# A change to a kernel

A Trainium2 kernel in raw Bass. Each change is traced through the code before it is run; then its result is given, and at the end why.

## The inputs

The reference program's inputs, by name, type and shape:

~~~text
L0_attn_a_x: float32 [4, 512, 128]
L0_attn_a_Wk: float32 [64, 128]
L0_attn_a_Wv: float32 [64, 128]
L0_attn_a_Wq: float32 [64, 128]
L0_attn_a_fast_alpha: float32 []
L0_attn_a_slow_alpha: float32 []
L0_attn_a_nm_w1: float32 [128, 64]
L0_attn_a_nm_b1: float32 [128]
L0_attn_a_nm_w2: float32 [64, 128]
L0_attn_a_nm_b2: float32 [64]
L0_attn_a_ir_w1: float32 [64, 128]
L0_attn_a_ir_b1: float32 [64]
L0_attn_a_ir_w2: float32 [1, 64]
L0_attn_a_ir_b2: float32 [1]
L0_attn_a_pw: float32 [3, 128]
L0_attn_a_Wo: float32 [128, 64]
L0_attn_a_norm_w: float32 [64]
L0_attn_b_wq: float32 [128, 1024]
L0_attn_b_wk: float32 [128, 1024]
L0_attn_b_wv: float32 [128, 1024]
L0_attn_b_wo: float32 [1024, 128]
L0_attn_b_proj: float32 [64, 64]
L0_attn_b_w1: float32 [128, 512]
L0_attn_b_b1: float32 [512]
L0_attn_b_w2: float32 [512, 128]
L0_attn_b_b2: float32 [128]
L0_attn_b_g1: float32 [128]
L0_attn_b_beta1: float32 [128]
L0_attn_b_g2: float32 [128]
L0_attn_b_beta2: float32 [128]
L0_ffn_w_gate: float32 [352, 128]
L0_ffn_w_up: float32 [352, 128]
L0_ffn_w_down: float32 [128, 352]
~~~

## The kernel

This version passes the check below. Parts that the changes do not touch are left out, as marked.

~~~python
import math
from contextlib import ExitStack
import numpy as np
import concourse.bass as bass
from concourse import mybir
F32 = mybir.dt.float32
I32 = mybir.dt.int32
ALU = mybir.AluOpType
ACT = mybir.ActivationFunctionType
AX = mybir.AxisListType.X
B, S, D = 4, 512, 128
P = 128
NT = S // P
NQ = 2
TT = NQ * NT
HB = P // 2
DS = 64
NF = 352
NBLK = 16
NH, DH = 16, 64
NP = NH // 2
DV = DH + 1
FF = 512
NJ = FF // P
LEVELS = 6
YSTEP = 4
LAG = 3
GATE = 0.1
LN_DECAY = math.log(1.0 - GATE)
SURPRISE = math.log(0.7 / 0.3)
PACKS = {
# ... lines 32 to 38 left out
def ap_of(x):
    return bass.AP(tensor=x.tensor, offset=x.offset, ap=[list(d) for d in x.ap])
def spread(x, axis, n):
    dims = [list(d) for d in x.ap]
    return bass.AP(tensor=x.tensor, offset=x.offset, ap=dims[:axis] + [[0, n]] + dims[axis:])
class Chain:
    def __init__(self, eng, sem):
        self.eng, self.sem, self.n = eng, sem, 0
    def __call__(self, ins):
        self.n += 1
        ins.then_inc(self.sem, 1)
        self.eng.wait_ge(self.sem, self.n)
def build_program(nc, x_in, pack, gate_up, alphas, out):
    ctx = ExitStack()
    with ctx:
        def sb(name, shape):
            return ctx.enter_context(nc.sbuf_tensor(name, shape, F32))
        def sem(name):
            return ctx.enter_context(nc.semaphore(name))
# ... lines 58 to 74 left out
        scal = sb("scal", [P, 6])
# ... lines 76 to 78 left out
        acol = sb("acol", [P, 2])
        kdcol = sb("kdcol", [P, 2])
        arow = pows[0:DS, :, P:2 * P]
        zscr = nc.dram_tensor("zscr", (2, P, 2, 2 * P), F32, kind="Internal").ap()
        X = sb("X", [P, TT, D])
        XB = sb("XB", [P, TT, D])
        Y = sb("Y", [P, TT, D])
        YT = sb("YT", [P, TT * P])
# ... lines 87 to 92 left out
        kqv = sb("kqv", [P, TT, 3 * DS + 3])
        kqk = sb("kqk", [P, TT, 3, DS])
        ss = sb("ss", [P, 2 * TT])
        rn = sb("rn", [P, 2 * TT])
        gn = sb("gn", [P, TT * P])
        gi = sb("gi", [DS, TT * P])
        ug = sb("ug", [P, TT])
        nu = sb("nu", [P, TT, DS])
        pmax = sb("pmax", [P, TT])
        pexp = sb("pexp", [P, TT, 3])
        psm = sb("psm", [P, TT, 3])
        kT = sb("kT", [DS, TT, 3, P])
        qTs = sb("qTs", [DS, TT, 2, P])
        R = sb("R", [P, TT, 2, P])
        LAT = sb("LAT", [P, TT, 4, P])
        LXc = sb("LXc", [P, TT, 2, P])
        LTb = sb("LTb", [P, TT, 2, P])
        LBD = sb("LBD", [P, TT, 2, P])
        kd = sb("kd", [P, 2, TT, DS])
        St = sb("St", [DS, NQ, NT + 1, 2, DS])
        W = sb("W", [P, TT, 2, DS])
        pf = sb("pf", [P, TT, 2, DS])
        qk = sb("qk", [P, TT])
        coef = sb("coef", [P, TT, 4])
        o = sb("o", [P, TT, DS])
        t64 = sb("t64", [P, TT, DS])
        u64 = sb("u64", [P, TT, DS])
        u2 = sb("u2", [P, TT])
        u2g = sb("u2g", [P, TT])
        nus = sb("nus", [P, TT, DS])
        nbias = sb("nbias", [P, TT])
        drow = sb("drow", [1, TT * P])
        nrow = sb("nrow", [1, TT, DS])
        gT = kT[:].rearrange("p n m k -> p (n m k)")[:, 0:TT * 2 * P].rearrange("p (n m k) -> p n m k", m=2, k=P)
        onT = gi[:]
        mdec = LBD[:].rearrange("p n m k -> p (n m k)")[:, 0:TT * P].rearrange("p (n k) -> p n k", k=P)
        flatX = LXc[:].rearrange("p n m k -> p (n m k)")
        flatT = LTb[:].rearrange("p n m k -> p (n m k)")
        gu_nat = flatX[0:88, 0:8 * P].rearrange("p (g k) -> p g k", k=P)
        gu_q = flatT[0:88, 0:8 * P].rearrange("p (g k) -> p g k", k=P)
        wdn_q = flatT[:, 8 * P:8 * P + NF]
        flatL = LAT[:].rearrange("p n m k -> p (n m k)")
        flatR = R[:].rearrange("p n m k -> p (n m k)")
        sg = flatL[:, 0:4 * NF].rearrange("p (a k) -> p a k", a=4)
        su = flatL[:, 4 * NF:8 * NF].rearrange("p (a k) -> p a k", a=4)
        hh = flatR[:, 0:4 * NF].rearrange("p (a k) -> p a k", a=2)
        hq = flatT[:, 0:4 * NF].rearrange("p (a k) -> p a k", a=2)
        hn = flatX[:, 0:4 * NF].rearrange("p (a k) -> p a k", a=2)
        hr = kqk[:].rearrange("p n m k -> p (n m k)")[:, 0:4 * NF].rearrange("p (a k) -> p a k", a=2)
        hqT = sb("hqT", [P, 2, 3 * P])
        hs = {n: sb(f"hs_{n}", [P, 4, 2 * NF // NBLK]) for n in ("max", "sc", "rc")}
        qa = big[:].rearrange("p n k -> p (n k)")
        qb_ = big2[:].rearrange("p n k -> p (n k)")
        qm = LBD[:].rearrange("p n m k -> p (n m k)")[:, 0:TT * P]
        qs = {n: sb(f"qs_{n}", [P, 64]) for n in ("max", "sc", "rc")}
        rq, rk, eq, ek = (flatX[:, j * S:(j + 1) * S] for j in range(4))
        flatA = flatL
        QT = flatA[:, 0:2 * S].rearrange("p (a k) -> p a k", a=2)
        KTp = flatA[:, 2 * S:4 * S].rearrange("p (a k) -> p a k", a=2)
        G = flatA.rearrange("p (q j k) -> p q j k", q=NQ, j=NJ)
        KN = flatT[:, 0:2 * S].rearrange("p (a k) -> p a k", a=2)
        AT = flatT[:, 2 * S:4 * S].rearrange("p (a c m k) -> p a c m k", a=2, c=NT, m=2)
        SC = R[:].rearrange("p (a c) m k -> p a c m k", a=2)
        VV = sb("VV", [P, 2, NT, 2, DV])
        KVs = big[:].rearrange("p n k -> p (n k)")[:, 0:12 * DV].rearrange("p (a c k) -> p a c k", a=2, c=3)
        den = sb("den", [P, 2, 4])
        rden = sb("rden", [P, 2, 4])
        ATT = gn[:, 0:S]
        PS = ctx.enter_context(nc.psum_tensor("PS", [P, 8, 512], F32))
        def bank(k):
            return PS[:, k, :]
        s_pack = {k: sem(f"s_pack_{k}") for k in PACKS}
        s_gu, s_al = sem("s_gu"), sem("s_al")
# ... lines 166 to 185 left out
        def end_turn(eng, name):
            eng.sem_inc(done, 1)
            eng.wait_ge(go[name], 1)
            eng.sem_clear(go[name])
        ident, tri = w["ident"], w["tri"]
        NS = NQ * NP
        def seq(x, q):
            return x[:, q * NT:(q + 1) * NT]
        @block.sync
        def _(sp):
            for j in range(2):
                sp.dma_start(pows[:, j, P + 1:P + 2], alphas[j].to_broadcast([P, 1]), allow_slow_non_contiguous=True).then_inc(s_al, 16)
            sp.dma_start(packed["a"][:], pack["a"]).then_inc(s_pack["a"], 16)
            sp.dma_start(packed["m"][:], pack["m"]).then_inc(s_pack["m"], 16)
            sp.dma_start(packed["s"][:], pack["s"]).then_inc(s_pack["s"], 16)
            for j in range(2):
                sp.dma_start(gu_nat[:, 4 * j:4 * j + 4, :], gate_up[j].rearrange("(g r) k -> r g k", r=88)).then_inc(s_gu, 16)
            sp.dma_start(packed["f"][:], pack["f"]).then_inc(s_pack["f"], 16)
            sp.dma_start(packed["b"][:], pack["b"]).then_inc(s_pack["b"], 16)
            sp.wait_ge(s_setd, 2)
            sp.dma_start(zscr[0], pows[:]).then_inc(s_scr, 16)
            sp.dma_start(zscr[1], bpows[:]).then_inc(s_scr, 16)
            sp.wait_ge(s_scr, 32)
            def z(scaled, j, offset, dims):
                return bass.AP(tensor=zscr.tensor, offset=(scaled * P * 2 + j) * 2 * P + offset, ap=dims)
            pitch = 4 * P - 1
            for j in range(2):
                for r in range(2):
                    sp.dma_start(decay_t[:, 2 * j + r, :], z(1, j, P - 1, [[pitch, P], [1, P]])).then_inc(s_dec, 16)
                sp.dma_start(acol[:, j:j + 1], z(0, j, P, [[1, P], [1, 1]]), allow_slow_non_contiguous=True).then_inc(s_dec, 16)
                sp.dma_start(kdcol[:, j:j + 1], z(1, j, 2 * P - 1, [[pitch, P], [1, 1]]), allow_slow_non_contiguous=True).then_inc(s_dec, 16)
            def turns(t):
                return t.rearrange("(a b) s d -> a b s d", b=NQ)
            with sp.Fori(0, B // NQ) as i:
                one = turns(x_in)[bass.ds(i, 1)].rearrange("a b (c p) d -> p (a b c) d", p=P)
                sp.dma_start(X[:], one).then_inc(e["x_in"], 16)
                sp.wait_ge(e["x_ready"], 2 * NQ)
                to = turns(out)[bass.ds(i, 1)].rearrange("a b (c p) d -> p (a b c) d", p=P)
                sp.dma_start(to, X[:]).then_inc(e["x_out"], 16)
                sp.wait_ge(e["x_out"], 16)
                sp.wait_ge(done, len(go))
                sp.sem_clear(range(first, last + 1))
                sp.sem_clear(done)
                for g in go.values():
                    sp.sem_inc(g, 1)
        def quantise(eng, step, src, dst, rows):
            n = src.shape[-1]
            nb = n // NBLK
# ... lines 234 to 246 left out
        def in_blocks(x):
            return x.rearrange("p (b k) -> p b k", k=NBLK)
        NG = TT // 2
        @block.vector
        def _(v):
# ... lines 252 to 264 left out
            chain0(v.tensor_scalar(scal[:, 2:4], scal[:, 0:2], -1.0, 1.0, ALU.mult, ALU.add))
            v.tensor_copy(scal[:, 4:6], a2k[:, :, 0]).then_inc(s_setd, 1)
            for j in range(2):
                ins = v.tensor_scalar(bpows[:, j, :], pows[:, j, :], scal[:, 2 + j:3 + j], None, ALU.mult)
# ... lines 269 to 278 left out
            v.wait_ge(s_pack["s"], 16)
            v.tensor_tensor(decay_d[:], decay_t[:, 0:4:2, :], spread(w["diag"], 1, 2), ALU.mult).then_inc(s_setd, 1)
            v.wait_ge(s_setp, 3)
            v.tensor_copy(wq_p, PS[:, 4:6, :].rearrange("p a n -> p (a n)")).then_inc(s_qkw, 1)
# ... lines 283 to 286 left out
            with v.Fori(0, B // NQ) as _i:
# ... lines 288 to 316 left out
                step(v.tensor_reduce(pmax[:], pw, AX, ALU.max))
                v.tensor_tensor(pexp[:], pw, spread(pmax[:], 2, 3), ALU.subtract).then_inc(e["pw_ready"], 1)
                v.wait_ge(e["kq_rn"], 1)
                step(v.tensor_tensor(kqk[:, :, 0:2, :], kq, spread(rn[:].rearrange("p (c s) -> p c s", s=2), 3, DS), ALU.mult))
                for q in range(NQ):
# ... lines 322 to 324 left out
                    step(v.tensor_tensor(seq(nu, q), bk[:, 0:NT * DS].rearrange("p (c k) -> p c k", k=DS), spread(w["nmb2"], 1, NT), ALU.add))
                v.tensor_tensor(kqk[:, :, 2, :], kqk[:, :, 0, :], spread(ug[:], 2, DS), ALU.mult).then_inc(e["gates_ready"], 1)
                for n in range(TT):
                    v.wait_ge(e["kk_psum"], n + 1)
                    kk = bank(n).rearrange("p (m k) -> p m k", m=4)
                    v.tensor_tensor(LAT[:, n], kk, decay_t[:], ALU.mult)
# ... lines 331 to 335 left out
                for k in range(LEVELS):
                    for n in range(TT):
# ... lines 338 to 344 left out
                        if k < LEVELS - 1:
                            for h in range(2):
                                ins = v.tensor_tensor(LBD[:, n, :, h * HB:(h + 1) * HB], pr[:, :, 0:HB],
                                                      w["diag"][:, h * HB:(h + 1) * HB].unsqueeze(1).to_broadcast([P, 2, HB]), ALU.mult)
                        ins.then_inc(e["lv_dve"], 1)
                for n in range(TT):
                    v.wait_ge(e["lv_dve"], (LEVELS - 1) * TT + n + 1)
                    for h in range(2):
                        ins = v.tensor_tensor(LBD[:, n, :, h * HB:(h + 1) * HB], LXc[:, n, :, HB:P],
                                              w["diag"][:, h * HB:(h + 1) * HB].unsqueeze(1).to_broadcast([P, 2, HB]), ALU.mult)
                    ins.then_inc(e["bd_ready"], 1)
                for n in range(TT):
                    v.wait_ge(e["r1_psum"], n + 1)
                    v.tensor_copy(R[:, n], bank(n)[:, 0:2 * P].rearrange("p (m k) -> p m k", m=2)).then_inc(e["r1_ready"], 1)
                for n in range(TT):
                    v.wait_ge(e["zx_psum"], n + 1)
                    v.wait_ge(e["r1_ready"], n + 1)
                    v.tensor_tensor(R[HB:P, n], R[HB:P, n], bank(n)[HB:P, 0:2 * P].rearrange("p (m k) -> p m k", m=2),
                                    ALU.subtract).then_inc(e["r_ready"], 1)
                step(v.tensor_tensor(t64[:], kqk[:, :, 0, :], kqk[:, :, 1, :], ALU.mult))
                step(v.tensor_reduce(qk[:], t64[:], AX, ALU.add))
                v.wait_ge(e["pexp_ready"], 1)
                step(v.tensor_reduce(pmax[:], psm[:], AX, ALU.add))
                step(v.reciprocal(pmax[:], pmax[:]))
                step(v.tensor_tensor(psm[:], psm[:], spread(pmax[:], 2, 3), ALU.mult))
                v.tensor_tensor(coef[:, :, 0:2], psm[:, :, 0:2], spread(scal[:, 0:2], 1, TT), ALU.mult)
                step(v.tensor_tensor(coef[:, :, 2:4], psm[:, :, 0:2], spread(scal[:, 2:4], 1, TT), ALU.mult))
                step(v.tensor_tensor(coef[:, :, 2:4], coef[:, :, 2:4], spread(qk[:], 2, 2), ALU.mult))
                for c in range(NT):
                    for q in range(NQ):
                        i, n = c * NQ + q, q * NT + c
                        v.wait_ge(e["w_psum"], i + 1)
                        v.wait_ge(e["r_ready"], n + 1)
                        v.tensor_tensor(W[:, n], R[:, n, :, 0:DS], bank(4 + q)[:, c * P:(c + 1) * P].rearrange("p (m k) -> p m k", m=2),
                                        ALU.subtract).then_inc(e["w_ready"], 1)
                    if c < NT - 1:
                        for q in range(NQ):
                            i = c * NQ + q
                            v.wait_ge(e["s_psum"], i + 1)
                            if c:
                                v.wait_ge(e["s_ready"], i - NQ + 1)
                            for m in range(2):
                                ins = v.scalar_tensor_tensor(St[:, q, c + 1, m, :], St[:, q, c, m, :], scal[0:DS, 4 + m:5 + m],
                                                             bank(6 + q)[0:DS, c * P + m * DS:c * P + (m + 1) * DS], ALU.mult, ALU.add)
                            ins.then_inc(e["s_ready"], 1)
                v.wait_ge(e["pf_ready"], NQ)
                step(v.tensor_tensor(t64[:], pf[:, :, 0, :], pf[:, :, 1, :], ALU.add))
                step(v.scalar_tensor_tensor(t64[:], t64[:], -0.5, kqv[:, :, 2 * DS:3 * DS], ALU.mult, ALU.add))
                step(v.tensor_tensor(t64[:], t64[:], t64[:], ALU.mult))
                step(v.tensor_reduce(u2[:], t64[:], AX, ALU.add))
                v.tensor_scalar(u2[:], u2[:], 1.0 / (1.0 + 1e-6), SURPRISE, ALU.mult, ALU.is_gt).then_inc(e["u2_ready"], 1)
                v.wait_ge(e["u2_ready"], 1)
                step(v.tensor_scalar(u2g[:], u2[:], GATE, None, ALU.mult))
                v.tensor_tensor(nus[:], nu[:], spread(u2g[:], 2, DS), ALU.mult).then_inc(e["nus_ready"], 1)
                for q in range(NQ):
                    v.wait_ge(e["mexp_ready"], q + 1)
                    v.tensor_tensor(seq(mdec, q), seq(mdec, q), spread(tri, 1, NT), ALU.mult).then_inc(e["mdec_ready"], 1)
                b4 = big[:].rearrange("p c (m k) -> p c m k", m=2)
                b5 = big2[:].rearrange("p c (m k) -> p c m k", m=2)
# ... lines 404 to 416 left out
                v.wait_ge(e["rms_rstd"], 1)
                v.tensor_tensor(o[:], o[:], spread(st["rstd"][:], 2, DS), ALU.mult).then_inc(e["on_ready"], 1)
                for q in range(NQ):
                    v.wait_ge(e["oa_psum"], q + 1)
                    v.tensor_tensor(seq(X, q), seq(X, q), bank(5 + q).rearrange("p (c k) -> p c k", k=D), ALU.add).then_inc(e["x1_ready"], 1)
                v.wait_ge(e["x1_ready"], NQ)
                def ffn(turn):
                    for q in range(NQ):
                        step(layernorm(q, X, Y))
                        flat = seq(Y, q).rearrange("p c k -> p (c k)")
                        quantise(v, step, flat, flat, P).then_inc(e["y_ready"], 1)
                        v.wait_ge(e["y_ready"], ((1, 4)[turn]) * NQ + q + 1)
                    def scales(g):
                        n, r = turn * NG + g, (turn * NG + g) % 4
                        v.wait_ge(e["h_ready"], n + 1)
                        if n >= 4:
                            v.wait_ge(e["hq_ready"], n - 3)
                        step(v.tensor_reduce(hs["max"][:, r], in_blocks(hh[:, n % 2]), AX, ALU.max, apply_absolute_value=True))
                        step(v.tensor_scalar(hs["sc"][:, r], hs["max"][:, r], 1.0 / 6.0, 1e-12, ALU.mult, ALU.max))
                        v.reciprocal(hs["rc"][:, r], hs["sc"][:, r]).then_inc(e["rc_ready"], 1)
                    def to_grid(g):
                        n = turn * NG + g
                        a, m, b_ = hn[:, n % 2], qm[:, 0:2 * NF], qb_[:, 0:2 * NF]
                        v.wait_ge(e["hn_ready"], n + 1)
                        step(v.tensor_scalar(m.bitcast(I32), a.bitcast(I32), 0x7F800000, None, ALU.bitwise_and))
                        step(v.tensor_scalar(m, m, 1.0, 1.5 * 2 ** 22, ALU.max, ALU.mult))
                        step(v.scalar_tensor_tensor(b_, a, 1.0 - 2.0 ** -24, m, ALU.mult, ALU.add))
                        if n >= 2:
                            v.wait_ge(e["hq_ready"], n - 1)
                        v.tensor_tensor(hr[:, n % 2], b_, m, ALU.subtract).then_inc(e["hr_ready"], 1)
                        v.wait_ge(e["hr_ready"], n + 1)
# ... lines 448 to 455 left out
                def down_sum(turn, q):
                    v.wait_ge(e["hqT_used"], turn * TT + (q + 1) * NT)
                    v.tensor_tensor(seq(X, q), seq(X, q), bank(7 * (1 - q)).rearrange("p (c k) -> p c k", k=D), ALU.add).then_inc(e["x_ready"], 1)
                ffn(0)
                def attention_input(q):
                    step(layernorm(q, X, XB))
                    layernorm(q, XB, Y, w["g1"], w["be1"]).then_inc(e["y_ready"], 1)
                def phi(p):
                    for bk, ex, to, n in ((bank(2), ek, KTp, "k"), (bank(1), eq, QT, "q")):
                        v.wait_ge(e[n + "exp_ready"], p + 1)
                        if p >= 2:
                            v.wait_ge(e["o_psum"], 2 * (p - 1))
                        v.scalar_tensor_tensor(to[:, p % 2], bk, 0.0, ex, ALU.max, ALU.add).then_inc(e[n + "_ready"], 1)
                def attended(q):
                    v.wait_ge(e["wo_done"], (q + 1) * NP)
                    v.tensor_tensor(seq(XB, q), seq(XB, q), bank(7).rearrange("p (c k) -> p c k", k=D), ALU.add).then_inc(e["att_ready"], 1)
                def mlp_input(q):
                    v.wait_ge(e["att_ready"], q + 1)
                    layernorm(q, XB, Y, w["g2"], w["be2"]).then_inc(e["y_ready"], 1)
                attention_input(0)
                phi(0)
                for p in range(NS):
                    for h in range(2):
                        v.wait_ge(e["sc_psum"], 2 * p + h + 1)
                        sc = bank(5 + h).rearrange("p (c k) -> p c k", k=P)
                        v.tensor_tensor(SC[:, p % 2, :, h, :], sc, spread(tri, 1, NT), ALU.mult).then_inc(e["sc_ready"], 1)
                    v.wait_ge(e["kv_psum"], p + 1)
                    kv = bank(0)[:, 0:3 * 2 * DV].rearrange("p (c k) -> p c k", c=3)
                    if p >= 2:
                        v.wait_ge(e["o_psum"], 2 * (p - 1))
                    v.tensor_tensor(KVs[:, p % 2], kv, spread(w["bd"], 1, 3), ALU.mult).then_inc(e["kvm_ready"], 1)
                    if p < NS - 1:
                        phi(p + 1)
                    for h in range(2):
# ... lines 490 to 497 left out
                        v.tensor_tensor(AT[:, p % 2, 2 * h:2 * h + 2].rearrange("p c m k -> p (c m) k"), oh[:, :, 0:DH],
                                        spread(rden[:, h], 2, DH), ALU.mult).then_inc(e["at_ready"], 1)
                    if p == 1:
                        attention_input(1)
# ... lines 502 to 511 left out
                    v.tensor_tensor(seq(X, q), seq(X, q), bank(q).rearrange("p (c k) -> p c k", k=D), ALU.add).then_inc(e["x3_ready"], 1)
                v.wait_ge(e["x3_ready"], NQ)
                ffn(1)
                end_turn(v, "vector")
        @block.gpsimd
        def _(g):
            g.memset(mhalf[:], -0.5).then_inc(s_mhalf, 1)
            g.wait_ge(s_mhalf, 1)
            g.wait_ge(s_ones, 1)
            g.wait_ge(s_dec, 16 * 8)
            g.wait_ge(s_pack["a"], 16)
            with g.Fori(0, B // NQ) as _i:
                def rstd(n):
                    g.wait_ge(e["ln_var"], n)
                    if n > 1:
                        g.wait_ge(e["ln_rstd"], n - 1)
                    q = (n - 1) % NQ if n not in (5, 6, 7, 8) else (n - 5) // 2
                    g.tensor_tensor(seq(st["rstd"], q), seq(st["var"], q), mhalf[:, 0:NT], ALU.pow).then_inc(e["ln_rstd"], 1)
                rstd(1)
                rstd(2)
                g.wait_ge(e["kq_ss"], 1)
                g.tensor_tensor(rn[:], ss[:], mhalf[:], ALU.pow).then_inc(e["kq_rn"], 1)
                g.memset(St[:, :, 0, :, :], 0.0)
                for n in range(TT):
                    g.wait_ge(e["lat_ready"], n + 1)
                    g.tensor_tensor(LTb[:, n], LAT[:, n, 0:4:3, :], spread(w["diag"], 1, 2), ALU.mult)
                    g.tensor_tensor(LXc[:, n, :, HB:P], spread(w["eyec"], 1, 2), LXc[:, n, :, 0:HB], ALU.subtract).then_inc(e["lt0_ready"], 1)
                def compact(k):
                    for n in range(TT):
                        g.wait_ge(e["lv_dve"], k * TT + n + 1)
                        g.tensor_tensor(LXc[:, n, :, 0:HB], LBD[:, n, :, 0:HB], LBD[:, n, :, HB:P], ALU.add).then_inc(e["lc_ready"], 1)
                vals = kqv[:, :, 2 * DS:3 * DS]
                compact(0)
                g.tensor_copy(R[:, :, 0, 0:DS], vals)
                compact(1)
                g.tensor_tensor(R[:, :, 1, 0:DS], vals, spread(ug[:], 2, DS), ALU.mult)
                for m in range(2):
                    compact(2 + m)
                    keys = kqk[:, :, 2 * m, :]
                    ins = g.tensor_tensor(R[:, :, m, DS:P], keys, acol[:, m:m + 1].unsqueeze(1).to_broadcast([P, TT, DS]), ALU.mult)
                ins.then_inc(e["r0_ready"], 1)
                compact(4)
                assert LEVELS == 6
                for m in range(2):
                    ins = g.tensor_tensor(kd[:, m], kqk[:, :, 2 * m, :], kdcol[:, m:m + 1].unsqueeze(1).to_broadcast([P, TT, DS]), ALU.mult)
                g.wait_ge(e["kT_ready"], TT)
                for m in range(2):
                    ins = g.tensor_tensor(qTs[:, :, m, :], kT[:, :, 1, :], spread(arow[:, m, :], 1, TT), ALU.mult)
                ins.then_inc(e["qTs_ready"], 1)
                g.wait_ge(e["rms_var"], 1)
                g.tensor_tensor(st["rstd"][:], st["var"][:], mhalf[:, 0:TT], ALU.pow).then_inc(e["rms_rstd"], 1)
                g.wait_ge(e["rms_rstd"], 1)
                def ffn(turn):
                    def product(i):
                        n = turn * NG + i
                        g.wait_ge(e["gu_ready"], 2 * n + 2)
                        if n >= 2:
                            g.wait_ge(e["hn_ready"], n - 1)
                        at = (2 * n) % 4
                        g.tensor_tensor(hh[:, n % 2], sg[:, at:at + 2].rearrange("p a k -> p (a k)"),
                                        su[:, at:at + 2].rearrange("p a k -> p (a k)"), ALU.mult).then_inc(e["h_ready"], 1)
                    def scaled(i):
                        n = turn * NG + i
                        g.wait_ge(e["rc_ready"], n + 1)
                        g.wait_ge(e["h_ready"], n + 1)
                        if n >= 2:
                            g.wait_ge(e["hr_ready"], n - 1)
                        g.tensor_tensor(in_blocks(hn[:, n % 2]), in_blocks(hh[:, n % 2]), spread(hs["rc"][:, n % 4], 2, NBLK),
                                        ALU.mult).then_inc(e["hn_ready"], 1)
                    def rescaled(i):
                        n = turn * NG + i
                        g.wait_ge(e["hr_ready"], n + 1)
                        if n >= 2:
                            g.wait_ge(e["hqT_psum"], 2 * (n - 1))
                        g.tensor_tensor(in_blocks(hq[:, n % 2]), in_blocks(hr[:, n % 2]), spread(hs["sc"][:, n % 4], 2, NBLK),
                                        ALU.mult).then_inc(e["hq_ready"], 1)
# ... lines 588 to 614 left out
        def _(a):
# ... lines 616 to 624 left out
            a.copy(w_dn[:, 0:2, :], bank(3)[:, 0:2 * P].rearrange("p (m k) -> p m k", m=2))
            a.copy(w_dn[0:NF - 2 * P, 2, :], bank(3)[0:NF - 2 * P, 2 * P:3 * P]).then_inc(s_seta, 1)
            with a.Fori(0, B // NQ) as _i:
                step = Chain(a, e["act_step"])
                def yT(n, q):
                    a.wait_ge(e["yT_psum"], (n - 1) * NQ + q + 1)
                    a.copy(YT[:, q * S:(q + 1) * S], bank(q)).then_inc(e["yT_ready"], 1)
                for q in range(NQ):
                    yT(1, q)
# ... lines 634 to 637 left out
                for q in range(NQ):
                    cols = slice(q * S, (q + 1) * S)
                    a.wait_ge(e["nm_psum"], q + 1)
                    a.activation(gn[:, cols], bank(6 + q), ACT.Gelu, bias=w["nmb1"])
                    a.wait_ge(e["ir_psum"], q + 1)
                    a.activation(gi[:, cols], bank(q)[0:DS, :], ACT.Gelu, bias=w["irb1"]).then_inc(e["gelu_ready"], 1)
                a.wait_ge(e["pw_ready"], 1)
                a.activation(psm[:], pexp[:], ACT.Exp).then_inc(e["pexp_ready"], 1)
                for n in range(TT):
                    a.wait_ge(e["kT_psum"], n + 1)
                    a.copy(kT[:, n].rearrange("p m k -> p (m k)"), bank(n)[0:DS, 0:3 * P]).then_inc(e["kT_ready"], 1)
                for k in range(LEVELS - 1):
                    for n in range(TT):
                        a.wait_ge(e["lT_psum"], k * TT + n + 1)
                        a.copy(LTb[:, n], bank(n)[:, 2 * P:4 * P].rearrange("p (m k) -> p m k", m=2)).then_inc(e["lT_ready"], 1)
                for n in range(TT):
                    a.wait_ge(e["xT_psum"], n + 1)
                    a.wait_ge(e["lT_ready"], (LEVELS - 2) * TT + n + 1)
                    a.copy(LTb[:, n], bank(n)[:, 2 * P:4 * P].rearrange("p (m k) -> p m k", m=2)).then_inc(e["xT_ready"], 1)
                for n in range(TT):
                    a.wait_ge(e["z_psum"], n + 1)
                    a.copy(LBD[HB:P, n], bank(n)[HB:P, 2 * P:4 * P].rearrange("p (m k) -> p m k", m=2)).then_inc(e["z_ready"], 1)
                a.wait_ge(e["qTs_ready"], 1)
                for n in range(TT):
                    a.wait_ge(e["gT_psum"], n + 1)
                    a.copy(gT[:, n].rearrange("p m k -> p (m k)"), bank(n)[0:DS, 0:2 * P]).then_inc(e["gT_ready"], 1)
                for q in range(NQ):
                    a.wait_ge(e["p_psum"], (NT - 1) * NQ + q + 1)
                    a.copy(seq(pf, q).rearrange("p c m k -> p (c m k)"), bank(2 + q)).then_inc(e["pf_ready"], 1)
                a.wait_ge(e["ct_psum"], 1)
                step(a.mul(nbias[:], bank(1)[:, 0:TT], -LN_DECAY))
                for q in range(NQ):
# ... lines 670 to 675 left out
                for c in range(1, NT):
                    for q in range(NQ):
                        a.wait_ge(e["nrow_psum"], (c - 1) * NQ + q + 1)
                        a.copy(nrow[:, q * NT + c, :], bank(1 + q)[0:1, c * DS:(c + 1) * DS]).then_inc(e["nrow_ready"], 1)
                for q in range(NQ):
                    a.wait_ge(e["onT_psum"], q + 1)
                    a.copy(onT[:, q * S:(q + 1) * S], bank(q)[0:DS, :]).then_inc(e["onT_ready"], 1)
                def ffn(turn, n_y):
                    for q in range(NQ):
# ... lines 685 to 690 left out
                    def out_of_psum(m):
                        a.wait_ge(e["hqT_psum"], m + 1)
                        if m >= 2:
                            a.wait_ge(e["hqT_used"], m - 1)
                        bk = bank((6, 1)[m % 2])
                        a.copy(hqT[:, m % 2, 0:2 * P], bk[:, 0:2 * P])
                        a.copy(hqT[0:NF - 2 * P, m % 2, 2 * P:3 * P], bk[0:NF - 2 * P, 2 * P:3 * P]).then_inc(e["hqT_ready"], 1)
                    for c in range(TT):
                        if c % 2 == 0 and c + 4 < TT:
# ... lines 700 to 702 left out
                def gate_up(turn, c):
                    n = turn * TT + c
                    a.wait_ge(e["gu_psum"], n + 1)
                    if n >= 4:
                        a.wait_ge(e["h_ready"], n // 2 - 1)
                    a.activation(sg[:, n % 4], bank(2 + 2 * (c % 2))[:, 0:NF], ACT.Silu)
                    a.copy(su[:, n % 4], bank(3 + 2 * (c % 2))[:, 0:NF]).then_inc(e["gu_ready"], 1)
                ffn(0, 2)
                yT(3, 0)
# ... lines 712 to 728 left out
                for p in range(NS + 1):
                    if p < NS:
                        a.wait_ge(e["kn_psum"], p + 1)
                        if p >= 2:
                            a.wait_ge(e["kv_psum"], p - 1)
                        a.copy(KN[:, p % 2], bank(4)).then_inc(e["kn_ready"], 1)
                    if p < NS - 1:
                        from_projection(p + 1)
                    if p:
                        a.wait_ge(e["atT_psum"], p)
                        if p > 1:
                            a.wait_ge(e["wo_done"], p - 1)
                        a.copy(ATT, bank(4)).then_inc(e["atT_ready"], 1)
                    if p == YSTEP:
                        a.wait_ge(e["yT_psum"], 2 * NQ + 2)
                        a.copy(YT[:, S:2 * S], bank(4)).then_inc(e["yT_ready"], 1)
                for q in range(NQ):
                    yT(4, q)
# ... lines 747 to 754 left out
        def _(t):
# ... lines 756 to 780 left out
            with t.Fori(0, B // NQ) as _i:
                def tile(n):
                    return YT[:, n * P:(n + 1) * P]
                def turn_y(k, q, to=None):
                    t.wait_ge(e["y_ready"], (k - 1) * NQ + q + 1)
                    if k > 1:
                        t.wait_ge(e["yT_ready"], (k - 1) * NQ + q)
                    for c in range(NT):
                        ins = t.transpose((bank(q) if to is None else to)[:, c * P:(c + 1) * P], Y[:, q * NT + c, :], ident)
                    ins.then_inc(e["yT_psum"], 1)
                def turned(k, q):
                    t.wait_ge(e["yT_ready"], (k - 1) * NQ + q + 1)
# ... lines 793 to 815 left out
                for n in range(TT):
                    for m in range(3):
                        ins = t.transpose(bank(n)[0:DS, m * P:(m + 1) * P], kqk[:, n, m, :], ident)
                    ins.then_inc(e["kT_psum"], 1)
                for n in range(TT):
                    t.wait_ge(e["kT_ready"], n + 1)
                    flat = kT[:, n].rearrange("p m k -> p (m k)")
                    t.matmul(bank(n)[:, 0:2 * P], kT[:, n, 0, :], flat[:, 0:2 * P], start=True, stop=True)
                    t.matmul(bank(n)[:, 2 * P:4 * P], kT[:, n, 2, :], flat[:, P:3 * P], start=True, stop=True).then_inc(e["kk_psum"], 1)
                def transposed_power(k, n):
                    t.wait_ge(e["lv_dve"], k * TT + n + 1)
                    for m in range(2):
                        ins = t.transpose(bank(n)[:, (2 + m) * P:(3 + m) * P], LBD[:, n, m, :], ident)
                    ins.then_inc(e["lT_psum"], 1)
                for k in range(LEVELS):
# ... lines 831 to 844 left out
                            transposed_power(k, n)
                for n in range(TT):
                    t.wait_ge(e["bd_ready"], n + 1)
                    for m in range(2):
                        ins = t.transpose(bank(n)[:, (2 + m) * P:(3 + m) * P], LBD[:, n, m, :], ident)
                    ins.then_inc(e["xT_psum"], 1)
                t.wait_ge(e["r0_ready"], 1)
                for n in range(TT):
                    t.wait_ge(e["xT_ready"], n + 1)
                    for m in range(2):
                        ins = t.matmul(bank(n)[:, m * P:(m + 1) * P], LTb[:, n, m, :], R[:, n, m, :], start=True, stop=True)
                    ins.then_inc(e["r1_psum"], 1)
                for n in range(TT):
                    t.wait_ge(e["r1_ready"], n + 1)
                    for m in range(2):
                        ins = t.matmul(bank(n)[HB:P, (2 + m) * P:(3 + m) * P], LAT[0:HB, n, 3 * m, HB:P], R[0:HB, n, m, :], start=True, stop=True)
                    ins.then_inc(e["z_psum"], 1)
                for n in range(TT):
                    t.wait_ge(e["z_ready"], n + 1)
                    for m in range(2):
                        ins = t.matmul(bank(n)[HB:P, m * P:(m + 1) * P], LTb[HB:P, n, m, HB:P], LBD[HB:P, n, m, :], start=True, stop=True)
                    ins.then_inc(e["zx_psum"], 1)
                for n in range(TT):
                    t.wait_ge(e["r_ready"], n + 1)
                    for m in range(2):
                        ins = t.transpose(bank(n)[0:DS, m * P:(m + 1) * P], R[:, n, m, DS:P], ident)
                    ins.then_inc(e["gT_psum"], 1)
                t.wait_ge(e["qTs_ready"], 1)
                for c in range(NT):
                    for q in range(NQ):
                        i, n = c * NQ + q, q * NT + c
                        t.wait_ge(e["gT_ready"], TT if c == 0 else n + 1)
                        if c:
                            t.wait_ge(e["s_ready"], i - NQ + 1)
                        for m in range(2):
                            ins = t.matmul(bank(4 + q)[:, c * P + m * DS:c * P + (m + 1) * DS], gT[:, n, m, :], St[:, q, c, m, :],
                                           start=True, stop=True)
                        ins.then_inc(e["w_psum"], 1)
                    for q in range(NQ):
                        i, n = c * NQ + q, q * NT + c
                        t.wait_ge(e["w_ready"], i + 1)
                        if c < NT - 1:
                            for m in range(2):
                                ins = t.matmul(bank(6 + q)[0:DS, c * P + m * DS:c * P + (m + 1) * DS], kd[:, m, n, :], W[:, n, m, :],
                                               start=True, stop=True)
                            ins.then_inc(e["s_psum"], 1)
                    for q in range(NQ):
                        n = q * NT + c
                        for m in range(2):
                            to = bank(2 + q)[:, c * P + m * DS:c * P + (m + 1) * DS]
                            t.matmul(to, LAT[:, n, 1 + m, :], W[:, n, m, :], start=True, stop=False)
                            ins = t.matmul(to, qTs[:, n, m, :], St[:, q, c, m, :], start=False, stop=True)
                        ins.then_inc(e["p_psum"], 1)
                t.wait_ge(e["u2_ready"], 1)
                t.matmul(bank(1)[:, 0:TT], tri, u2[:], start=True, stop=True).then_inc(e["ct_psum"], 1)
                for q in range(NQ):
                    for c in range(NT):
                        ins = t.matmul(bank(4 * q)[:, c * P:(c + 1) * P], u2[:, q * NT + c:q * NT + c + 1].to_broadcast([P, P]), tri, start=True, stop=True)
                    ins.then_inc(e["ct_psum"], 1)
                t.wait_ge(e["nus_ready"], 1)
# ... lines 905 to 935 left out
                    def gate_up_of(c):
                        n = turn * TT + c
                        if c % NT == 0:
                            if c == 0:
                                turn_y(k_y, 0)
                            turned(k_y, c // NT)
                        if n >= 2:
                            t.wait_ge(e["gu_ready"], n - 1)
                        for j in range(2):
                            ins = t.matmul(bank(2 + 2 * (c % 2) + j)[:, 0:NF], tile(c), w_gu[:, j * NF:(j + 1) * NF], start=True, stop=True)
                        ins.then_inc(e["gu_psum"], 1)
# ... lines 947 to 985 left out
                def out_project(p):
                    t.wait_ge(e["atT_ready"], p + 1)
                    if p == NP:
                        t.wait_ge(e["att_ready"], 1)
                    h = p % NP
                    for c in range(NT):
                        ins = t.matmul(bank(7)[:, c * P:(c + 1) * P], ATT[:, c * P:(c + 1) * P], w["wo"][:, h * P:(h + 1) * P],
                                       start=(h == 0 and c == 0), stop=(h == NP - 1), skip_group_check=True)
                    ins.then_inc(e["wo_done"], 1)
                def turn_attention(p):
                    t.wait_ge(e["at_ready"], 2 * p + 2)
                    t.wait_ge(e["kn_ready"], min(p + 2, NS))
                    for c in range(NT):
                        ins = t.transpose(bank(4)[:, c * P:(c + 1) * P], AT[:, p % 2, c].rearrange("p m k -> p (m k)"), ident)
                    ins.then_inc(e["atT_psum"], 1)
# ... lines 1001 to 1072 left out
def rows_of(a, n=P):
    return a.reshape(-1, n, a.shape[1]).transpose(1, 0, 2).reshape(n, -1)
def kernel(**inputs):
# ... lines 1076 to 1078 left out
    def bc(a):
        return np.broadcast_to(a.reshape(1, -1), (P, a.size))
    def col(a):
        return a.reshape(-1, 1)
# ... lines 1083 to 1107 left out
    d = {k: nc.dram_tensor(k, a.shape, F32, kind="ExternalInput").ap() for k, a in arrays.items()}
    out = nc.dram_tensor("y", (B, S, D), F32, kind="ExternalOutput").ap()
# ... lines 1110 to 1113 left out
~~~

## The check

Each version is built for the chip and then run in the instruction-level simulator with its race detector on. The run must end, and the outputs must be finite and agree with the reference within bounds. A version can fail by a data race, a semaphore race, a deadlock, NaN or inf, wrong values, a read of memory that it has not written, or a refusal by the build. The simulator fills memory that was never written with NaN and refuses most reads of bytes that still belong to an earlier tile. The race detector takes semaphore waits and drains, with what follows from them, as order. Queue order serves between TensorE's matmuls and transposes, except in the row-tile case below; on another engine it does not order a compute instruction's write after an earlier compute instruction's read, whatever the distance. It also counts as data races, when nothing orders them, two engines on one PSUM bank and 32-partition quadrant, reads included; two matmuls from different row tiles of one tiling mode into one bank and quadrant; and two Pool instructions in which different Q7 cores both read or both write the same 16 partitions, the cores being counted from each operand's start partition. A wait on an engine's compute instruction covers its earlier compute instructions. Most reads of SBUF or PSUM bytes last written under another tensor's name are refused, padding included.

## Change 1, to the kernel above

~~~diff
--- before.py
+++ after.py
@@ -101,15 +101,15 @@
         pmax = sb("pmax", [P, TT])
         pexp = sb("pexp", [P, TT, 3])
         psm = sb("psm", [P, TT, 3])
-        kT = sb("kT", [DS, TT, 3, P])
-        qTs = sb("qTs", [DS, TT, 2, P])
-        R = sb("R", [P, TT, 2, P])
+        kT = sb("kT", [P, TT, 3, P])
+        qTs = sb("qTs", [P, TT, P])
+        R = sb("R", [P, TT, 2, 2, DS])
         LAT = sb("LAT", [P, TT, 4, P])
         LXc = sb("LXc", [P, TT, 2, P])
         LTb = sb("LTb", [P, TT, 2, P])
         LBD = sb("LBD", [P, TT, 2, P])
-        kd = sb("kd", [P, 2, TT, DS])
-        St = sb("St", [DS, NQ, NT + 1, 2, DS])
+        kd = sb("kd", [P, TT, 2, DS])
+        St = sb("St", [P, NQ, NT, 2, DS])
         W = sb("W", [P, TT, 2, DS])
         pf = sb("pf", [P, TT, 2, DS])
         qk = sb("qk", [P, TT])
@@ -123,7 +123,7 @@
         nbias = sb("nbias", [P, TT])
         drow = sb("drow", [1, TT * P])
         nrow = sb("nrow", [1, TT, DS])
-        gT = kT[:].rearrange("p n m k -> p (n m k)")[:, 0:TT * 2 * P].rearrange("p (n m k) -> p n m k", m=2, k=P)
+        gT = kT[:].rearrange("p n m k -> p (n m k)")[:, 0:TT * P].rearrange("p (n k) -> p n k", k=P)
         onT = gi[:]
         mdec = LBD[:].rearrange("p n m k -> p (n m k)")[:, 0:TT * P].rearrange("p (n k) -> p n k", k=P)
         flatX = LXc[:].rearrange("p n m k -> p (n m k)")
@@ -132,7 +132,7 @@
         gu_q = flatT[0:88, 0:8 * P].rearrange("p (g k) -> p g k", k=P)
         wdn_q = flatT[:, 8 * P:8 * P + NF]
         flatL = LAT[:].rearrange("p n m k -> p (n m k)")
-        flatR = R[:].rearrange("p n m k -> p (n m k)")
+        flatR = R[:].rearrange("p n s m k -> p (n s m k)")
         sg = flatL[:, 0:4 * NF].rearrange("p (a k) -> p a k", a=4)
         su = flatL[:, 4 * NF:8 * NF].rearrange("p (a k) -> p a k", a=4)
         hh = flatR[:, 0:4 * NF].rearrange("p (a k) -> p a k", a=2)
@@ -152,7 +152,7 @@
         G = flatA.rearrange("p (q j k) -> p q j k", q=NQ, j=NJ)
         KN = flatT[:, 0:2 * S].rearrange("p (a k) -> p a k", a=2)
         AT = flatT[:, 2 * S:4 * S].rearrange("p (a c m k) -> p a c m k", a=2, c=NT, m=2)
-        SC = R[:].rearrange("p (a c) m k -> p a c m k", a=2)
+        SC = flatR.rearrange("p (a c m k) -> p a c m k", a=2, c=NT, m=2)
         VV = sb("VV", [P, 2, NT, 2, DV])
         KVs = big[:].rearrange("p n k -> p (n k)")[:, 0:12 * DV].rearrange("p (a c k) -> p a c k", a=2, c=3)
         den = sb("den", [P, 2, 4])
@@ -355,11 +355,12 @@
                     ins.then_inc(e["bd_ready"], 1)
                 for n in range(TT):
                     v.wait_ge(e["r1_psum"], n + 1)
-                    v.tensor_copy(R[:, n], bank(n)[:, 0:2 * P].rearrange("p (m k) -> p m k", m=2)).then_inc(e["r1_ready"], 1)
+                    v.tensor_copy(R[:, n].rearrange("p s m k -> p (s m k)"), bank(n)[:, 0:2 * P]).then_inc(e["r1_ready"], 1)
                 for n in range(TT):
                     v.wait_ge(e["zx_psum"], n + 1)
                     v.wait_ge(e["r1_ready"], n + 1)
-                    v.tensor_tensor(R[HB:P, n], R[HB:P, n], bank(n)[HB:P, 0:2 * P].rearrange("p (m k) -> p m k", m=2),
+                    R_low = R[HB:P, n].rearrange("p s m k -> p (s m k)")
+                    v.tensor_tensor(R_low, R_low, bank(n)[HB:P, 0:2 * P],
                                     ALU.subtract).then_inc(e["r_ready"], 1)
                 step(v.tensor_tensor(t64[:], kqk[:, :, 0, :], kqk[:, :, 1, :], ALU.mult))
                 step(v.tensor_reduce(qk[:], t64[:], AX, ALU.add))
@@ -375,7 +376,7 @@
                         i, n = c * NQ + q, q * NT + c
                         v.wait_ge(e["w_psum"], i + 1)
                         v.wait_ge(e["r_ready"], n + 1)
-                        v.tensor_tensor(W[:, n], R[:, n, :, 0:DS], bank(4 + q)[:, c * P:(c + 1) * P].rearrange("p (m k) -> p m k", m=2),
+                        v.tensor_tensor(W[:, n], R[:, n, 0], bank(4 + q)[:, c * P:(c + 1) * P].rearrange("p (m k) -> p m k", m=2),
                                         ALU.subtract).then_inc(e["w_ready"], 1)
                     if c < NT - 1:
                         for q in range(NQ):
@@ -384,8 +385,9 @@
                             if c:
                                 v.wait_ge(e["s_ready"], i - NQ + 1)
                             for m in range(2):
-                                ins = v.scalar_tensor_tensor(St[:, q, c + 1, m, :], St[:, q, c, m, :], scal[0:DS, 4 + m:5 + m],
-                                                             bank(6 + q)[0:DS, c * P + m * DS:c * P + (m + 1) * DS], ALU.mult, ALU.add)
+                                rows = slice(m * DS, (m + 1) * DS)
+                                ins = v.scalar_tensor_tensor(St[rows, q, c + 1, m, :], St[rows, q, c, m, :], scal[rows, 4 + m:5 + m],
+                                                             bank(6 + q)[rows, c * P + m * DS:c * P + (m + 1) * DS], ALU.mult, ALU.add)
                             ins.then_inc(e["s_ready"], 1)
                 v.wait_ge(e["pf_ready"], NQ)
                 step(v.tensor_tensor(t64[:], pf[:, :, 0, :], pf[:, :, 1, :], ALU.add))
@@ -515,6 +517,7 @@
                 end_turn(v, "vector")
         @block.gpsimd
         def _(g):
+            g.memset(St[:], 0.0)
             g.memset(mhalf[:], -0.5).then_inc(s_mhalf, 1)
             g.wait_ge(s_mhalf, 1)
             g.wait_ge(s_ones, 1)
@@ -527,11 +530,11 @@
                         g.wait_ge(e["ln_rstd"], n - 1)
                     q = (n - 1) % NQ if n not in (5, 6, 7, 8) else (n - 5) // 2
                     g.tensor_tensor(seq(st["rstd"], q), seq(st["var"], q), mhalf[:, 0:NT], ALU.pow).then_inc(e["ln_rstd"], 1)
+                step = Chain(g, e["pool_step"])
                 rstd(1)
                 rstd(2)
                 g.wait_ge(e["kq_ss"], 1)
                 g.tensor_tensor(rn[:], ss[:], mhalf[:], ALU.pow).then_inc(e["kq_rn"], 1)
-                g.memset(St[:, :, 0, :, :], 0.0)
                 for n in range(TT):
                     g.wait_ge(e["lat_ready"], n + 1)
                     g.tensor_tensor(LTb[:, n], LAT[:, n, 0:4:3, :], spread(w["diag"], 1, 2), ALU.mult)
@@ -542,22 +545,22 @@
                         g.tensor_tensor(LXc[:, n, :, 0:HB], LBD[:, n, :, 0:HB], LBD[:, n, :, HB:P], ALU.add).then_inc(e["lc_ready"], 1)
                 vals = kqv[:, :, 2 * DS:3 * DS]
                 compact(0)
-                g.tensor_copy(R[:, :, 0, 0:DS], vals)
+                g.tensor_copy(R[:, :, 0, 0, :], vals)
                 compact(1)
-                g.tensor_tensor(R[:, :, 1, 0:DS], vals, spread(ug[:], 2, DS), ALU.mult)
+                g.tensor_tensor(R[:, :, 0, 1, :], vals, spread(ug[:], 2, DS), ALU.mult)
                 for m in range(2):
                     compact(2 + m)
                     keys = kqk[:, :, 2 * m, :]
-                    ins = g.tensor_tensor(R[:, :, m, DS:P], keys, acol[:, m:m + 1].unsqueeze(1).to_broadcast([P, TT, DS]), ALU.mult)
+                    ins = g.tensor_tensor(R[:, :, 1, m, :], keys, acol[:, m:m + 1].unsqueeze(1).to_broadcast([P, TT, DS]), ALU.mult)
                 ins.then_inc(e["r0_ready"], 1)
                 compact(4)
                 assert LEVELS == 6
                 for m in range(2):
-                    ins = g.tensor_tensor(kd[:, m], kqk[:, :, 2 * m, :], kdcol[:, m:m + 1].unsqueeze(1).to_broadcast([P, TT, DS]), ALU.mult)
+                    step(g.tensor_tensor(kd[:, :, m, :], kqk[:, :, 2 * m, :], kdcol[:, m:m + 1].unsqueeze(1).to_broadcast([P, TT, DS]), ALU.mult))
                 g.wait_ge(e["kT_ready"], TT)
                 for m in range(2):
-                    ins = g.tensor_tensor(qTs[:, :, m, :], kT[:, :, 1, :], spread(arow[:, m, :], 1, TT), ALU.mult)
-                ins.then_inc(e["qTs_ready"], 1)
+                    step(g.tensor_tensor(qTs[m * DS:(m + 1) * DS], kT[0:DS, :, 1, :], spread(arow[:, m, :], 1, TT), ALU.mult))
+                g.sem_inc(e["qTs_ready"], 1)
                 g.wait_ge(e["rms_var"], 1)
                 g.tensor_tensor(st["rstd"][:], st["var"][:], mhalf[:, 0:TT], ALU.pow).then_inc(e["rms_rstd"], 1)
                 g.wait_ge(e["rms_rstd"], 1)
@@ -645,7 +648,7 @@
                 a.activation(psm[:], pexp[:], ACT.Exp).then_inc(e["pexp_ready"], 1)
                 for n in range(TT):
                     a.wait_ge(e["kT_psum"], n + 1)
-                    a.copy(kT[:, n].rearrange("p m k -> p (m k)"), bank(n)[0:DS, 0:3 * P]).then_inc(e["kT_ready"], 1)
+                    a.copy(kT[0:DS, n].rearrange("p m k -> p (m k)"), bank(n)[0:DS, 0:3 * P]).then_inc(e["kT_ready"], 1)
                 for k in range(LEVELS - 1):
                     for n in range(TT):
                         a.wait_ge(e["lT_psum"], k * TT + n + 1)
@@ -660,7 +663,7 @@
                 a.wait_ge(e["qTs_ready"], 1)
                 for n in range(TT):
                     a.wait_ge(e["gT_psum"], n + 1)
-                    a.copy(gT[:, n].rearrange("p m k -> p (m k)"), bank(n)[0:DS, 0:2 * P]).then_inc(e["gT_ready"], 1)
+                    a.copy(gT[:, n], bank(n)[:, 0:P]).then_inc(e["gT_ready"], 1)
                 for q in range(NQ):
                     a.wait_ge(e["p_psum"], (NT - 1) * NQ + q + 1)
                     a.copy(seq(pf, q).rearrange("p c m k -> p (c m k)"), bank(2 + q)).then_inc(e["pf_ready"], 1)
@@ -819,9 +822,9 @@
                     ins.then_inc(e["kT_psum"], 1)
                 for n in range(TT):
                     t.wait_ge(e["kT_ready"], n + 1)
-                    flat = kT[:, n].rearrange("p m k -> p (m k)")
-                    t.matmul(bank(n)[:, 0:2 * P], kT[:, n, 0, :], flat[:, 0:2 * P], start=True, stop=True)
-                    t.matmul(bank(n)[:, 2 * P:4 * P], kT[:, n, 2, :], flat[:, P:3 * P], start=True, stop=True).then_inc(e["kk_psum"], 1)
+                    flat = kT[0:DS, n].rearrange("p m k -> p (m k)")
+                    t.matmul(bank(n)[:, 0:2 * P], kT[0:DS, n, 0, :], flat[:, 0:2 * P], start=True, stop=True)
+                    t.matmul(bank(n)[:, 2 * P:4 * P], kT[0:DS, n, 2, :], flat[:, P:3 * P], start=True, stop=True).then_inc(e["kk_psum"], 1)
                 def transposed_power(k, n):
                     t.wait_ge(e["lv_dve"], k * TT + n + 1)
                     for m in range(2):
@@ -848,27 +851,29 @@
                     for m in range(2):
                         ins = t.transpose(bank(n)[:, (2 + m) * P:(3 + m) * P], LBD[:, n, m, :], ident)
                     ins.then_inc(e["xT_psum"], 1)
+                def sides(x):
+                    return x[:, 0:2 * P].rearrange("p (s m k) -> p s m k", s=2, m=2)
+                def both(x):
+                    return x.rearrange("p m k -> p (m k)")
                 t.wait_ge(e["r0_ready"], 1)
                 for n in range(TT):
                     t.wait_ge(e["xT_ready"], n + 1)
                     for m in range(2):
-                        ins = t.matmul(bank(n)[:, m * P:(m + 1) * P], LTb[:, n, m, :], R[:, n, m, :], start=True, stop=True)
+                        ins = t.matmul(sides(bank(n))[:, :, m, :], LTb[:, n, m, :], R[:, n, :, m, :], start=True, stop=True)
                     ins.then_inc(e["r1_psum"], 1)
                 for n in range(TT):
                     t.wait_ge(e["r1_ready"], n + 1)
                     for m in range(2):
-                        ins = t.matmul(bank(n)[HB:P, (2 + m) * P:(3 + m) * P], LAT[0:HB, n, 3 * m, HB:P], R[0:HB, n, m, :], start=True, stop=True)
+                        ins = t.matmul(bank(n)[HB:P, (2 + m) * P:(3 + m) * P].rearrange("p (s k) -> p s k", s=2), LAT[0:HB, n, 3 * m, HB:P], R[0:HB, n, :, m, :], start=True, stop=True)
                     ins.then_inc(e["z_psum"], 1)
                 for n in range(TT):
                     t.wait_ge(e["z_ready"], n + 1)
                     for m in range(2):
-                        ins = t.matmul(bank(n)[HB:P, m * P:(m + 1) * P], LTb[HB:P, n, m, HB:P], LBD[HB:P, n, m, :], start=True, stop=True)
+                        ins = t.matmul(sides(bank(n))[HB:P, :, m, :], LTb[HB:P, n, m, HB:P], LBD[HB:P, n, m, :].rearrange("p (s k) -> p s k", s=2), start=True, stop=True)
                     ins.then_inc(e["zx_psum"], 1)
                 for n in range(TT):
                     t.wait_ge(e["r_ready"], n + 1)
-                    for m in range(2):
-                        ins = t.transpose(bank(n)[0:DS, m * P:(m + 1) * P], R[:, n, m, DS:P], ident)
-                    ins.then_inc(e["gT_psum"], 1)
+                    t.transpose(bank(n)[:, 0:P], both(R[:, n, 1]), ident).then_inc(e["gT_psum"], 1)
                 t.wait_ge(e["qTs_ready"], 1)
                 for c in range(NT):
                     for q in range(NQ):
@@ -876,24 +881,19 @@
                         t.wait_ge(e["gT_ready"], TT if c == 0 else n + 1)
                         if c:
                             t.wait_ge(e["s_ready"], i - NQ + 1)
-                        for m in range(2):
-                            ins = t.matmul(bank(4 + q)[:, c * P + m * DS:c * P + (m + 1) * DS], gT[:, n, m, :], St[:, q, c, m, :],
-                                           start=True, stop=True)
-                        ins.then_inc(e["w_psum"], 1)
+                        t.matmul(bank(4 + q)[:, c * P:(c + 1) * P], gT[:, n], both(St[:, q, c]), start=True, stop=True).then_inc(e["w_psum"], 1)
                     for q in range(NQ):
                         i, n = c * NQ + q, q * NT + c
                         t.wait_ge(e["w_ready"], i + 1)
                         if c < NT - 1:
-                            for m in range(2):
-                                ins = t.matmul(bank(6 + q)[0:DS, c * P + m * DS:c * P + (m + 1) * DS], kd[:, m, n, :], W[:, n, m, :],
-                                               start=True, stop=True)
-                            ins.then_inc(e["s_psum"], 1)
+                            t.matmul(bank(6 + q)[:, c * P:(c + 1) * P], both(kd[:, n]), both(W[:, n]), start=True, stop=True).then_inc(e["s_psum"], 1)
                     for q in range(NQ):
                         n = q * NT + c
+                        to = bank(2 + q)[:, c * P:(c + 1) * P]
+                        t.matmul(to, qTs[:, n], both(St[:, q, c]), start=True, stop=False, skip_group_check=True)
                         for m in range(2):
-                            to = bank(2 + q)[:, c * P + m * DS:c * P + (m + 1) * DS]
-                            t.matmul(to, LAT[:, n, 1 + m, :], W[:, n, m, :], start=True, stop=False)
-                            ins = t.matmul(to, qTs[:, n, m, :], St[:, q, c, m, :], start=False, stop=True)
+                            ins = t.matmul(to[:, m * DS:(m + 1) * DS], LAT[:, n, 1 + m, :], W[:, n, m, :], start=False, stop=True,
+                                           skip_group_check=True)
                         ins.then_inc(e["p_psum"], 1)
                 t.wait_ge(e["u2_ready"], 1)
                 t.matmul(bank(1)[:, 0:TT], tri, u2[:], start=True, stop=True).then_inc(e["ct_psum"], 1)
~~~

### Trace

1. Hunks in order.
 - `kT` goes to P partitions. `qTs` becomes [P, TT, P], with m moved into the partitions. `R` becomes [P, TT, s, m, DS]. `kd` becomes [P, TT, 2, DS]. `St` becomes [P, NQ, NT, 2, DS].
 - `gT` becomes a [P, TT, P] view of `kT`; `flatR` and `SC` are rewritten.
 - Vector: the r1 copy, `R_low`, the `W` input, and the state update on `rows` of banks 6 and 7.
 - Pool: one `memset(St[:])` before the loop replaces the per-turn memset. A `Chain` on `e["pool_step"]` is added; `R`, `kd` and `qTs` writes change; `sem_inc(qTs_ready)` is added.
 - ACT: `kT[0:DS]` and `gT[:, n]` copies.
 - PE: kk on `kT[0:DS]`; r1, z and zx with 3-D patterns; one gT transpose; single w and s matmuls; p as one start matmul plus two accumulating ones.

2. Space and flat views. `qTs` shrinks from 8·2·128·4 = 8192 to 4096 bytes per partition and `St` from 5 to 4 slots. `kT` keeps 12288, because a tensor reserves its bytes on all partitions. `flatR` is still 8·2·2·64 = 2048 elements, and `SC` with a=2, c=4, m=2 leaves k=128 as before. `hh` takes 1408 of them. Nothing grows.

3. Layout of R. Pool writes values to s=0 and keys·acol to s=1. The r1 matmul streams `R[:, n, :, m, :]`, two runs of 64, into `sides(bank(n))[:, :, m, :]`, columns s·128 + m·64. Bank columns 0:256 are therefore in order (s m k), which is what `R[:, n].rearrange("p s m k -> p (s m k)")` copies. z puts (s k) at columns (2+m)·128; ACT copies that to `LBD[HB:P, n]`, and zx reads `LBD[..., m, :]` as (s k) and writes `sides`. `R_low` subtracts matching columns. Each matmul's pair of patterns has 128 moving columns inside one bank, and each is its own start/stop group. The layouts agree.

4. Block products. The transpose of `both(R[:, n, 1])` gives rows m·64+k. With `St` block diagonal, w at column m·64+v sums only rows of block m. s has rows m·64+k and columns m'·64+v; Vector takes `bank(6 + q)[rows, c*P + m*DS:...]`, the diagonal blocks. The off-diagonal blocks are never read.

5. Is `St` zero off the diagonal in both turns? The memset covers all 128 partitions and all four slots. The only later writes are `St[rows, q, c + 1, m, :]` for c = 0, 1, 2, thus slots 1 to 3, diagonal blocks only. Slot 0 is never written again, so turn 2 starts from zero without the removed memset. Slot 4 is gone, and c stops at 2, so no index overruns.

6. Does anything order that memset before PE reads? `mhalf` is memset next and increments `s_mhalf`; Pool's `g.wait_ge(s_mhalf, 1)` covers the earlier memset. Pool then raises `qTs_ready`, which PE awaits before the first w. Vector's first state write follows `s_psum`, from PE. Ordered.

7. Pool qTs. For m=1 the output starts at 64 and both inputs at 0. Cores 0 to 3, by operand start, then write partitions 64 to 127, partitions other Pool instructions give to cores 4 to 7. Could that race? Each kd and qTs instruction goes through `step`, which waits for its own increment: counts 1, 2 for kd and 3, 4 for qTs. The wait at 1 covers `compact(4)` and the R writes; the wait at 4 precedes the next `pow`. The Trainium skill's GPSIMD page asks for just such a wait between Pool instructions whose cores differ. Shapes are [64, 8, 128] throughout.

8. `g.sem_inc(e["qTs_ready"], 1)` is a sequencer instruction. The Trainium skill's PSUM page warns that such an increment is no completion signal. Here the preceding waits for counts 3 and 4 have already shown the writes complete, and count 2 shows kd, so PE and ACT get a true order.

9. Does `pool_step` exist, and is it used once? The definition of `e` is left out, as is the tail of the Pool block; no printed line settles either. If it lies in `e`, the clear of `range(first, last + 1)` should reset it between turns like `act_step`; that span is not printed either.

10. gT over kT. `a.copy(gT[:, n], bank(n)[:, 0:P])` overwrites flat columns n·128 of kT. Pool's kT reads end before `qTs_ready`, which ACT awaits; PE's kk reads precede the transposes that raise `gT_psum`. Partitions 64 to 127 of kT are written by this copy for all eight n before w, since c=0 waits `gT_ready` for TT. kk and Pool read only `kT[0:DS]`, so no unwritten half is touched.

11. Upper quadrants are newly written by PE in three places.
 - gT transpose n: waits `r_ready` n+1, after Vector's read of bank n; ACT's z read came earlier through `z_ready`.
 - Banks 6, 7: s at c=0 follows all `gT_ready`. s at c=1 waits `w_ready` i+1, and Vector's W at c=1 is queued after its state updates of c=0, so the wait covers those reads.
 - Banks 4, 5: w at c=1, i=2 waits `s_ready` 1, after both W reads of c=0; at c=3, i=6 it waits 5. All accesses are ordered.

12. p accumulation. The first matmul starts over 128 columns, clearing the bank's bits and setting those columns. The m=0 and m=1 LAT matmuls then add on columns 0:64 and 64:128. At c=1 the start clears the bits of c=0's columns, but by the Trainium skill's PSUM page only bits go, not data, and c=0 is finished. All operands use K=128, so row tiles do not mix. `W` is waited for through `w_ready` in the preceding loop. ACT reads bank 2 at `p_psum` 7 and bank 3 at 8.

13. State update operands. For m=1 `St`, `scal` and the PSUM input all start at partition 64, with one PSUM input. `scal[:, 4:6]` is written on all P partitions; `a2k` itself is left out. Count check: c=1, q=0 waits `s_ready` 1, and PE waits the same for slot 1.

14. Weighing. No printed line gives a race, stall, unwritten read or wrong sum. The riskiest new access is Pool's shifted `qTs[m * DS:(m + 1) * DS]` write, closed by `step(...)` before the `sem_inc`. What remains open is the unseen `pool_step` name. The forecast is a pass.

Verdict before the run: it passes the check (chance of passing: 82 in 100).

### Result

The version passed the check.

## Why change 1 passed

A near version failed with a data race:

~~~text
RaceCondition: Serialization hazard (Pool instruction with Q7 core 4 writing SBUF partitions 64-79 then Pool instruction with Q7 core 0 writing SBUF partitions 64-79): the earlier instruction is Pool instruction #72 and engine Pool is only synchronized with Pool instructions through #61 when the current instruction issues; two Q7 cores both reading, or both writing, the same 16 SBUF partitions at the same time can corrupt data and hang the Pool engine (seen on trn2 hardware). Make the Pool engine wait for the earlier instruction's completion before it issues the current one.
Earlier instruction:
[cut]
~~~

From that version to this one:

~~~diff
--- before.py
+++ after.py
@@ -531,4 +531,5 @@
                     q = (n - 1) % NQ if n not in (5, 6, 7, 8) else (n - 5) // 2
                     g.tensor_tensor(seq(st["rstd"], q), seq(st["var"], q), mhalf[:, 0:NT], ALU.pow).then_inc(e["ln_rstd"], 1)
+                step = Chain(g, e["pool_step"])
                 rstd(1)
                 rstd(2)
@@ -556,9 +557,9 @@
                 assert LEVELS == 6
                 for m in range(2):
-                    ins = g.tensor_tensor(kd[:, :, m, :], kqk[:, :, 2 * m, :], kdcol[:, m:m + 1].unsqueeze(1).to_broadcast([P, TT, DS]), ALU.mult)
+                    step(g.tensor_tensor(kd[:, :, m, :], kqk[:, :, 2 * m, :], kdcol[:, m:m + 1].unsqueeze(1).to_broadcast([P, TT, DS]), ALU.mult))
                 g.wait_ge(e["kT_ready"], TT)
                 for m in range(2):
-                    ins = g.tensor_tensor(qTs[m * DS:(m + 1) * DS], kT[0:DS, :, 1, :], spread(arow[:, m, :], 1, TT), ALU.mult)
-                ins.then_inc(e["qTs_ready"], 1)
+                    step(g.tensor_tensor(qTs[m * DS:(m + 1) * DS], kT[0:DS, :, 1, :], spread(arow[:, m, :], 1, TT), ALU.mult))
+                g.sem_inc(e["qTs_ready"], 1)
                 g.wait_ge(e["rms_var"], 1)
                 g.tensor_tensor(st["rstd"][:], st["var"][:], mhalf[:, 0:TT], ALU.pow).then_inc(e["rms_rstd"], 1)
~~~

The place most easily broken is Pool's `qTs[m * DS:(m + 1) * DS]` write. For m=1 its output starts at partition 64, so Q7 core 0 writes 64-79. The preceding `kd[:, :, m, :]` writes start at partition 0, so core 4 writes 64-79 there. Nothing in Pool program order keeps those two cores apart.

In the passing version both loops go through `step(...)`, a `Chain` that does `ins.then_inc(self.sem, 1)` and then `wait_ge(self.sem, self.n)`. Both kd writes have completed at count 2, before the first qTs write issues; count 4 covers both qTs writes before `g.sem_inc(e["qTs_ready"], 1)` and the later `pow`.

The near version had plain `ins = g.tensor_tensor(...)` in both loops. Between them stood only `g.wait_ge(e["kT_ready"], TT)`, which waits on ACT copies. Its message reports core 4 then core 0 writing 64-79, with instruction #72 unsynchronized and Pool ordered only through #61. The message does not name the lines; #72 is likely a kd write and the later instruction the m=1 qTs write.

The deciding rule, that two cores may not both write the same 16 partitions unwaited, comes from the message, which states it was seen on trn2 hardware. The GPSIMD page's warning covers the related case of a read.

The trace in hindsight. The forecast was right. Step 7 decided it, with counts 1 to 4 recounted correctly, and step 8 covers the `sem_inc`.

Step 7 is false where it says the page "asks for just such a wait between Pool instructions whose cores differ": the page asks for it when one reads partitions a different core wrote; the write-write rule is the message's.

Step 11 is false in "newly written by PE in three places": there are two, the gT transpose and banks 6 and 7. The old w matmuls already wrote `bank(4 + q)[:, ...]`, all 128 partitions.

Step 9 rested on left-out lines; the pass settles in the simulator that `pool_step` exists and serves both turns.

To carry over. When a Pool instruction's output is moved to start at another partition, check that a Pool wait that covers the earlier instruction's completion, or an explicit Pool drain, separates it from other Pool instructions that write the same 16 partitions with a different Q7 core.
